# A change to a kernel

A Trainium2 kernel in raw Bass. Each change is traced through the code before it is run; then its result is given, and at the end why.

## The kernel

This version passes the check below. Parts that the changes do not touch are left out, as marked.

~~~python
from contextlib import ExitStack
import concourse.bacc as _bacc
import concourse.mybir as _mybir
import numpy as np
from concourse.bass_utils import run_bass_kernel_spmd as _run
def build(nc, A, out):
    import concourse.bass as bass
    from concourse import mybir
    ALU = mybir.AluOpType
    ACT = mybir.ActivationFunctionType
    AX = mybir.AxisListType
    F32 = mybir.dt.float32
    U32 = mybir.dt.uint32
    F16 = mybir.dt.float16
    P = 128
    E = 128
    B = A["x"].shape[1]
    T = 128
    GB = 4
# ... lines 20 to 22 left out
    DH = E // H
# ... lines 24 to 31 left out
    with ExitStack() as ctx:
# ... lines 33 to 36 left out
        ps = ctx.enter_context(nc.psum_tensor("bank", [P, 8, 512], F32))
        banks = [ps[:, i, :] for i in range(8)]
        X = sb("X", [P, B, E])
# ... lines 40 to 51 left out
        C = A["ctxT"].shape[2]
        NH = 16
        DX = E // NH
        QD = 4
        NQ = NH // QD
        KV = DX + 1
        cwq = sb("cwq", [P, E])
        cwqT = sb("cwqT", [P, E])
        cwkvT = sb("cwkvT", [P, 2 * DX])
        cwcT = sb("cwcT", [P, E])
        wks = sb("wks", [P, P // DX, DX])
        ident16, ones16 = sb("ident16", [P, P], F16), sb("ones16", [P, P], F16)
        iotaC = sb("iotaC", [P, C])
        thr, mult = sb("thr", [P, 1]), sb("mult", [P, 1])
        bmask = sb("bmask", [P, QD], F16)
        x1s = [sb(f"x1s{p}", [P, E]) for p in range(4)]
        ctxs = [sb(f"ctxs{p}", [P, C]) for p in range(4)]
        FW = E + C
        c_k, c_v = FW, FW + C
        Fs = [sb(f"Fs{p}", [P, FW]) for p in range(4)]
        mv9 = [sb(f"mv9{p}", [C, KV]) for p in range(4)]
        qs = [sb(f"qs{p}", [P, NQ, T], F16) for p in range(4)]
        top8 = sb("top8", [P, 8])
        idx8 = sb("idx8", [P, 8], U32)
        qhl = [sb(f"qhl{p}", [P, 2, T], F16) for p in range(2)]
        qtrip = nc.dram_tensor("qtrip", [4, 2, P, T], F16).ap()
        onehot = [sb(f"onehot{p}", [P, C], F16) for p in range(2)]
        src = [sb(f"src{p}", [P, C], F16) for p in range(4)]
        bd = [sb(f"bd{p}", [P, QD, C], F16) for p in range(4)]
        w9 = [sb(f"w9{p}", [C, 32]) for p in range(4)]
        outT = sb("outT", [P, QD * T])
        mx16 = [sb(f"mx16{p}", [P, NQ, 1 + QD], F16) for p in range(2)]
        Ex = [sb(f"Ex{p}", [C, NQ, QD * T]) for p in range(2)]
        rden = sb("rden", [P, NH])
        at = [sb(f"at{p}", [P, E]) for p in range(2)]
        aT = sb("aT", [P, E])
        r2 = [sb(f"r2{p}", [P, E]) for p in range(2)]
        st2 = sb("st2", [P, 6])
        mv2 = [sb(f"mv2{p}", [P, 2]) for p in range(2)]
        ln2 = sb("ln2", [P, 1])
        rs2 = [sb(f"rs2{p}", [P, 1]) for p in range(2)]
        MASK, TOPS = 96, 96 + 1 + QD
        c_y2, c_s, c_n, c_n1, c_lg, c_rk = 0, 128, 208, 288, 290, 306
        NE = A["rw"].shape[1]
        TOP = 4
        I = A["w1"].shape[2]
        NI = I // P
        N_TOK = B * T
# ... lines 100 to 114 stand in the diff
        WROW = I + NI * E + NI + E
        xs = nc.dram_tensor("xs", [LAST + P, ROW], F32).ap()
        ys = nc.dram_tensor("ys", [N_TOK * TOP, E], F32).ap()
        rw = sb("rw", [P, NE])
        rb = sb("rb", [P, NE])
        xrow = [sb(f"xrow{p}", [P, TOP, E + 4]) for p in range(4)]
        x2Tb = sb("x2Tb", [P, T])
        lgs = sb("lgs", [P, NE])
        rtops = sb("rtops", [P, 4, 8])
        ridx = sb("ridx", [P, 8], U32)
        onehots = sb("onehots", [P, TOP, NE])
        slotsel = sb("slotsel", [P, TOP, NE])
        chosen = sb("chosen", [P, NE], F16)
        before = sb("before", [P, NE], F16)
        slot_e = sb("slot_e", [P, NE])
        slots = [sb(f"slots{p}", [P, TOP], U32) for p in range(4)]
        results = sb("results", [P, B, TOP], U32)
        topl, gates = (sb(n, [P, B, TOP]) for n in ("topl", "gates"))
        gsum, grec = sb("gsum", [P, B]), sb("grec", [P, B])
        iotaE, baseE = sb("iotaE", [P, NE]), sb("baseE", [P, NE])
        upper16 = sb("upper16", [P, P], F16)
        pad = sb("pad", [P, RW])
        JT = N_TOK // P + 1
        steps128 = sb("steps128", [1, JT])
        tile_no = sb("tile_no", [1, NL_])
        ones_e, capE = sb("ones_e", [1, NE]), sb("capE", [P, NE])
        first_part = ExitStack()
        def passing(name, shape, dt=F32):
            return first_part.enter_context(nc.sbuf_tensor(name, shape, dt))
        xTg = [passing(f"xTg{p}", [P, GC]) for p in range(2)]
        ee, ll = (passing(n, [P, 3, GC]) for n in ("ee", "ll"))
        sg = [passing(f"sg{p}", [P, 3, GC]) for p in range(2)]
        k, q, N, dleaf, eK, eQ = (passing(n, [P, GC]) for n in ("k", "q", "N", "dleaf", "eK", "eQ"))
        v = [passing(f"v{p}", [P, GC]) for p in range(2)]
        dlev, wK, wQ = (passing(n, [P, NL, NB8]) for n in ("dlev", "wK", "wQ"))
        Kleaf, Qleaf = passing("Kleaf", [P, GC]), passing("Qleaf", [P, GC])
        Lk = [passing(f"Lk{l}", [P, GC]) for l in range(NL)]
        Rq = [passing(f"Rq{l}", [P, GC // 2] if l < 2 else [P, H, GC // 2]) for l in range(NL)]
        AT = [passing(f"AT{p}", [P, H, GB, T]) for p in range(2)]
        og, osq, lms, rms, on, r1 = (passing(n, [P, GC]) for n in ("og", "osq", "lms", "rms", "on", "r1"))
        st1 = passing("st1", [P, GB, 6])
        mv1 = passing("mv1", [P, GB, 2])
        ln1, rs1, nm1 = (passing(n, [P, GB]) for n in ("ln1", "rs1", "nm1"))
        first_part.close()
        count = sb("count", [1, NE])
        over = sb("over", [1, NE, JT])
        ntile, last_tile = sb("ntile", [1, NE]), sb("last_tile", [1, NE])
# ... lines 162 to 164 left out
        tile_row, tile_col = sb("tile_row", [1, NL_], U32), sb("tile_col", [1, NL_], U32)
        FB = 2
        NF = B // FB
        YB = 12
# ... lines 169 to 180 left out
        wcur = [expert_part(f"wcur{p}", [P, PAIR, WROW]) for p in range(WR)]
        xin = [expert_part(f"xin{p}", [P, PAIR, RW]) for p in range(XR)]
        xinT = [expert_part(f"xinT{p}", [P, PAIR * P]) for p in range(2)]
        hid = [expert_part(f"hid{p}", [P, PAIR, NI, P]) for p in range(2)]
        yout = [expert_part(f"yout{p}", [P, PAIR, E]) for p in range(WR)]
        second_part.close()
        yin = [sb(f"yin{p}", [P, FB, TOP * E]) for p in range(YB)]
        S = {}
        def s(name):
            if name not in S:
                S[name] = sem(name)
            return S[name]
        def pause(eng):
            eng.sem_inc(s("waits_over"), 1)
# ... lines 195 to 209 left out
        def there(i, c):
            return not isinstance(i, int) or 0 <= c < B
        def tiles_of(m):
            return NT - PAIR * (NP - 1) if isinstance(m, int) and m == NP - 1 else PAIR
        def sent(m):
            return 16 * sum(tiles_of(k) for k in range(m % WR, m + 1, WR))
# ... lines 216 to 220 left out
        def free(eng, name, n):
            if not (isinstance(n, int) and n < 1):
# ... lines 223 to 233 left out
        def _(sp):
# ... lines 235 to 252 left out
            def refetch(i, c):
                b, p = 4 * i + c, c % 4
                if isinstance(i, int) and b + 4 < FULL + 7:
                    sp.wait_ge(s("x1_ready"), (b + 4) // GB + 1)
                sp.wait_ge(s("F_ps"), b + 1)
                pause(sp)
                fetch(b + 4, p)
            def save(i, c):
                b, p = 4 * i + c, c % 4
                sp.wait_ge(s("x2_ready"), b + 1)
                pause(sp)
                sp.dma_start(Xf[:, bass.ds(b * E, E)], xrow[p][:, 0, 0:E]).then_inc(s(f"x2_saved{p}"), 16)
            def query_out(i, c):
                b, p = 4 * i + c, c % 4
                sp.wait_ge(s("qlo_ready"), b + 1)
                pause(sp)
                free(sp, "L2_ps", NQ * (b - 3))
                pause(sp)
                sp.dma_start(qtrip[p].rearrange("k p t -> p k t"), qhl[p % 2][:, :, :]).then_inc(s("q_out"), 16)
            def query_in(i, c):
                b, p = 4 * i + c, c % 4
                sp.wait_ge(s("q_out"), 16 * b + 16)
                pause(sp)
# ... lines 276 to 278 left out
            wall_parts = [(slice(0, I), w1v)] + [(slice(I + n * E, I + (n + 1) * E), w2v[n]) for n in range(NI)]
# ... lines 280 to 283 left out
            WALL_DMAS, WALL_FROM, WALL_STEPS = 4 * (1 + NI), B - 1, 5
# ... lines 285 to 287 left out
            def step(i, c):
# ... lines 289 to 296 left out
                if c == WALL_FROM and isinstance(i, int):
                    sp.wait_ge(s("x1_ready"), NG)
                    sp.dma_start(wall[:, :, 2 * I:2 * I + NI], A["b1T"]).then_inc(s("wall_in"), 16)
                    sp.dma_start(wall[:, :, 2 * I + NI:WROW], A["b2rep"]).then_inc(s("wall_in"), 16)
                if isinstance(i, int) and WALL_FROM <= c < WALL_FROM + WALL_STEPS:
# ... lines 302 to 312 left out
            with ExitStack() as regs:
                row = [regs.enter_context(sp.register(f"row{j}")) for j in range(PAIR)]
                def load(i, d):
                    m = XR * i + d
                    sp.reg_load(row, tile_row[0:1, bass.ds(PAIR * m, PAIR)])
                    if not (isinstance(i, int) and i < 1):
                        sp.wait_ge(s(f"y_out{d % WR}"), 16 * PAIR * (2 * i + d // WR - 1))
                        pause(sp)
                    for j in range(tiles_of(m)):
                        sp.dma_start(xin[d][:, j, :], xs[bass.ds(sp.snap(row[j], min_val=0, max_val=LAST), P), 0:RW]).then_inc(s(f"rows_in{d}"), 16)
                for d in range(XR):
                    load(0, d)
                with sp.Fori(1, ROUNDS - 1) as i:
                    for d in range(XR):
                        load(i, d)
                for d in range(XR):
                    load(ROUNDS - 1, d)
            sp.wait_ge(s("w_ready"), NP)
            sp.wait_ge(s("xinT_ready"), NP)
            sp.wait_ge(s("hid_ready"), NP)
            sp.wait_ge(s("y_ready"), NP)
            for d in range(XR):
                sp.wait_ge(s(f"rows_in{d}"), 16 * sum(tiles_of(m) for m in range(d, NP, XR)))
            for m in range(NP - WR, NP):
                sp.wait_ge(s(f"y_out{m % WR}"), sent(m))
# ... lines 338 to 352 left out
        def _(pool):
            n = 0
            def done(ins):
                nonlocal n
                n += 1
                ins.then_inc(s("pool_setup"), 1)
# ... lines 359 to 384 left out
            def level_decay(g):
                free(pool, "decay_exp", 2 * g)
                for l, h in enumerate(HALVES):
# ... lines 388 to 390 left out
                    ins = pool.tensor_tensor(dlev[:, l, :].rearrange("p (n m) -> p n m", m=m), mids, anchor, ALU.subtract)
                ins.then_inc(s("decays"), 1)
# ... lines 393 to 452 left out
                done(pool.memset(qs[p][MASK:MASK + 1, :, :], 1.0))
                done(pool.memset(src[p][MASK:P, :], 0.0))
                done(pool.memset(mv9[p][:, DX:KV], 1.0))
                done(pool.memset(w9[p][:, :], 0.0))
            setup_steps["cross"] = n
            for g in range(3, NG):
                first_part_step(g)
            words = xs.rearrange("n w -> (n w)").unsqueeze(1)
            def keys(i, c):
                b, p = 4 * i + c, c % 4
                pool.wait_ge(s("klo_ready"), b + 1)
                pool.wait_ge(s("aux_ready"), b + 1)
                free(pool, "L2_ps", NQ * (b - 3))
                pool.tensor_tensor(bd[p][0:TOPS, :, :], src[p][0:TOPS, :].unsqueeze(1).to_broadcast([TOPS, QD, C]),
                                   bmask[0:TOPS, :].unsqueeze(2).to_broadcast([TOPS, QD, C]), ALU.mult).then_inc(s("bd_ready"), 1)
            def scatter(i, c, paced=False):
                b, p = 4 * i + c, c % 4
                pool.wait_ge(s("row_to"), b + 1)
                pool.wait_ge(s("slots_ready"), b + 1)
                pause(pool)
                for r in range(TOP):
                    if paced and r == 1:
                        pool.wait_ge(s("mx_ready"), NQ * (b + 7) + 1)
                        pause(pool)
                    if paced and r == 2:
                        pool.wait_ge(s("x2_ready"), b + 4)
                        pause(pool)
                    if paced and r == 3:
                        pool.wait_ge(s("mx_ready"), NQ * (b + 7) + NQ)
                        pause(pool)
                    pool.indirect_dma_start(words, bass.IndirectOffsetOnAxis(ap=slots[p][:, r:r + 1], axis=0),
                                            xrow[p][:, r, 0:RW], None).then_inc(s(f"scattered{p}"), 16)
            def row_numbers(i, c):
                b, p, q = 4 * i + c, c % 4, i + c // 4
                if not (isinstance(q, int) and q < 1):
                    pool.wait_ge(s(f"scattered{p}"), 16 * TOP * q)
                pool.tensor_copy(xrow[p][:, :, E:RW].bitcast(U32), results[:, bass.ds(b, 1), :].rearrange("p b k -> p k b")).then_inc(s("row_to"), 1)
            def step(i, c):
                if there(i, c + 1):
                    keys(i, c + 1)
                if there(i, c - 6):
                    scatter(i, c - 6, there(i, c + 1))
                if there(i, c - 3):
                    row_numbers(i, c - 3)
            steps(pool, step)
            scatter(0, B - 1)
            def results_to_rows(i, d):
# ... lines 500 to 508 stand in the diff
            with pool.Fori(0, ROUNDS - 1) as i:
                for d in range(XR):
                    results_to_rows(i, d)
            for d in range(XR):
                results_to_rows(ROUNDS - 1, d)
            pool.wait_ge(s("table_steps"), GATE_STEPS)
            for f in BY_POOL:
                weigh_rows(pool, f).then_inc(s("weighed_by_pool"), 1)
        @block.tensor
        def _(pe):
            psU, psQ, psG, psV1 = banks[0], banks[1], banks[2], banks[0]
            psN, psL = banks[3:5], {2: banks[5], 3: banks[6]}
            psO, psM, psY, psW = banks[7], banks[7], banks[7], banks[7]
            HP = [slice(h * DH, (h + 1) * DH) for h in range(H)]
            def forgets(g):
                pe.wait_ge(s(f"xT_in{g % 2}"), 16 * (g // 2) + 16)
                free(pe, "v_ready", g)
                pe.matmul(psU[:, :], wk[:, :], xTg[g % 2][:, :], start=True, stop=True).then_inc(s("u_ps"), 1)
            def queries1(g):
                free(pe, "q_ready", g)
                pe.matmul(psQ[:, :], wq[:, :], xTg[g % 2][:, :], start=True, stop=True)
                pe.matmul(psG[:, :], wg[:, :], xTg[g % 2][:, :], start=True, stop=True).then_inc(s("qg_ps"), 1)
            def values1(g):
                pe.wait_ge(s("exps"), 2 * g + 1)
                for b in range(GB):
                    mm = pe.matmul(psV1[:, b * E:(b + 1) * E], xTg[g % 2][:, b * T:(b + 1) * T], wv[:, :], start=True, stop=True)
                mm.then_inc(s("v_ps"), 1)
            def near_levels(g):
                pe.wait_ge(s("keys_ready"), 4 * g + KEYS[1])
                pe.wait_ge(s("query_sides"), 4 * g + SIDES[1])
                free(pe, "taken", 3 * g)
                for b in range(GB):
                    for h in range(H):
                        pe.matmul(psN[h][0:64, b * 64:(b + 1) * 64], Lk[0][HP[h], b * T:b * T + 64], Rq[0][HP[h], b * 64:(b + 1) * 64], start=True, stop=True)
                for n in range(2):
                    rows = slice(64 * n, 64 * n + 32)
                    for b in range(GB):
                        for h in range(H):
                            mm = pe.matmul(psN[h][rows, 256 + b * 32:256 + (b + 1) * 32], Lk[1][HP[h], b * T + 64 * n:b * T + 64 * n + 32],
                                           Rq[1][HP[h], b * 64 + 32 * n:b * 64 + 32 * n + 32], start=True, stop=True)
                mm.then_inc(s("A_ps"), 1)
            def far_level(g, l):
                pe.wait_ge(s("keys_ready"), 4 * g + KEYS[l])
                pe.wait_ge(s("query_sides"), 4 * g + SIDES[l])
                free(pe, "taken", 3 * (g - 1) + TAKE[l])
                for b in range(GB):
                    out_ = psL[l][:, :].rearrange("p (h b t) -> p h b t", h=H, b=GB)[:, :, b, :]
                    mm = pe.matmul(out_, Lk[l][:, b * T:(b + 1) * T], Rq[l][:, :, b * 64:(b + 1) * 64], start=True, stop=True)
                mm.then_inc(s("A_ps"), 1)
            def leaves(g):
# ... lines 559 to 561 left out
                for b in range(GB):
                    for h in range(H):
                        c = slice(b * T, (b + 1) * T)
                        mm = pe.matmul(psN[h][:, c], Kleaf[HP[h], c], Qleaf[HP[h], c], start=True, stop=True)
                mm.then_inc(s("A_ps"), 1)
            def attended(g):
# ... lines 568 to 571 left out
                for b in range(GB):
                    for h in range(H):
                        mm = pe.matmul(psO[HP[h], b * T:(b + 1) * T], v[g % 2][:, b * E + h * DH:b * E + (h + 1) * DH], AT[g % 2][:, h, b, :], start=True, stop=True)
                mm.then_inc(s("o_ps"), 1)
# ... lines 576 to 578 left out
            def project_out(g):
                pe.wait_ge(s("on_ready"), g + 1)
                for b in range(GB):
                    mm = pe.matmul(psY[:, b * E:(b + 1) * E], on[:, b * T:(b + 1) * T], won[:, :], start=True, stop=True)
                mm.then_inc(s("y_ps"), 1)
# ... lines 584 to 592 left out
            psF, psQx, psB, psD, psL1, psV, psL2, psT = banks[0], banks[0][:, 384:512], banks[1], banks[2], banks[3], banks[4], banks[5:7], banks[7]
# ... lines 594 to 613 left out
            def maxrows(i, c):
# ... lines 615 to 617 left out
                for j in range(NQ):
                    mm = pe.matmul(psL2[0][MASK:TOPS, j * T:(j + 1) * T], mx16[p % 2][:, j, :], ident16[:, :], start=True, stop=True)
                mm.then_inc(s("M_ps"), 1)
            def logits(i, c, j):
# ... lines 622 to 624 left out
                for h in range(QD):
                    mm = pe.matmul(psL2[j % 2][0:C, h * T:(h + 1) * T], bd[p][0:TOPS, h, :], qs[p][0:TOPS, j, :], start=True, stop=True)
                mm.then_inc(s("L2_ps"), 1)
            def values(i, c, half):
# ... lines 629 to 631 left out
                for j in range(2 * half, 2 * half + 2):
                    mm = pe.matmul(psV[32 * j:32 * j + 32, :], w9[p][:, :], Ex[p % 2][:, j, :], start=True, stop=True)
                if half:
                    mm.then_inc(s("V_ps"), 1)
            def back(i, c):
# ... lines 637 to 641 left out
                for h in range(QD):
                    mm = pe.transpose(psB[:, h * P:(h + 1) * P], outT[:, h * T:(h + 1) * T], ident[:, :])
                return mm
# ... lines 645 to 736 left out
                if g >= 1:
                    attended(g - 1)
                queries1(g + 1)
                if g >= 1:
                    head_sums(g - 1)
                values1(g + 1)
                near_levels(g)
                if g >= 1:
                    project_out(g - 1)
            far_level(NG - 2, 3)
            far_level(NG - 2, 2)
            leaves(NG - 2)
            pe.wait_ge(s("pool_setup"), setup_steps["cross"])
            pe.wait_ge(s("wks_ready"), 1)
            pe.wait_ge(s("v_ready"), NG)
            pe.wait_ge(s("exps"), 2 * NG)
            front(0, 0)
            pe.sem_inc(s("bank_ps"), 1)
            attended(NG - 2)
            front(0, 1)
            scores(0, 0).then_inc(s("bank_ps"), 1)
            head_sums(NG - 2)
            queries(0, 0)
            near_levels(NG - 1)
            pe.wait_ge(s("select_steps"), 2)
            scores(0, 1)
            front(0, 2)
            selection(0, 0).then_inc(s("bank_ps"), 1)
            project_out(NG - 2)
            far_level(NG - 1, 3)
            far_level(NG - 1, 2)
            queries(0, 1)
            leaves(NG - 1)
            pe.wait_ge(s("select_steps"), 4)
            scores(0, 2)
            front(0, 3)
            selection(0, 1).then_inc(s("bank_ps"), 1)
            pe.wait_ge(s("taken"), 3 * NG)
            greatest(0, 0, 0)
            attended(NG - 1)
            for j in range(1, NQ):
                greatest(0, 0, j)
            queries(0, 2)
            head_sums(NG - 1)
            step(0, 1)
            project_out(NG - 1)
            steps(pe, step, first=2)
# ... lines 784 to 790 stand in the diff
                i, d = i + d // XR, d % XR
                m = XR * i + d
                pe.wait_ge(s(f"rows_in{d}"), 16 * PAIR * i + 16 * tiles_of(m))
                if not (isinstance(m, int) and m < 2):
                    pe.wait_ge(s("xinT_ready"), m - 1)
                for j in range(tiles_of(m)):
                    mm = pe.transpose(psX[d % 2][:, j * P:(j + 1) * P], xin[d][:, j, 0:E], ident[:, :])
                mm.then_inc(s("xinT_ps"), 1)
            def hidden(i, d):
                m = XR * i + d
                pe.wait_ge(s("xinT_ready"), m + 1)
                pe.wait_ge(s("w_ready"), m + 1)
                if not (isinstance(m, int) and m < 2):
# ... lines 804 to 810 stand in the diff
                pe.wait_ge(s("hid_ready"), m + 1)
                if not (isinstance(m, int) and m < 2):
                    pe.wait_ge(s("y_ready"), m - 1)
                for j in range(tiles_of(m)):
                    for c in range(NI):
                        mm = pe.matmul(psY3[d % 2][:, j * E:(j + 1) * E], hid[d % 2][:, j, c, :], wcur[d % WR][:, j, I + c * E:I + (c + 1) * E], start=(c == 0), stop=(c == NI - 1))
# ... lines 817 to 833 stand in the diff
            round_of(ROUNDS - 1)
            def expert_sum(f):
                if f in BY_ACT:
                    pe.wait_ge(s("weighed_by_act"), BY_ACT.index(f) + 1)
                elif f in BY_DVE:
                    pe.wait_ge(s("weighed_by_dve"), BY_DVE.index(f) + 1)
                else:
                    pe.wait_ge(s("weighed_by_pool"), BY_POOL.index(f) + 1)
                free(pe, "r3_ready", f - 3)
                for j in range(TOP):
                    mm = pe.matmul(banks[f % 4][:, 0:FB * E].rearrange("p (c e) -> p c e", c=FB), ident[:, :], yin[f % YB][:, :, j * E:(j + 1) * E],
                                   start=(j == 0), stop=(j == TOP - 1))
                mm.then_inc(s("sum_ps"), 1)
            def keep_busy():
                pe.matmul(banks[7][:, :], ident[:, :], X[:, 0:4, :].rearrange("p b e -> p (b e)"), start=True, stop=True)
            pe.wait_ge(s("xinT_ready"), NP)
            pe.wait_ge(s("hid_ready"), NP)
            pe.wait_ge(s("y_ready"), NP)
            for m in range(NP - WR, NP):
                pe.wait_ge(s(f"y_out{m % WR}"), sent(m))
                keep_busy()
                keep_busy()
            for n in range(4):
                keep_busy()
            for f in range(NF):
                expert_sum(f)
        @block.scalar
        def _(act):
            psU, psV1, psM, psW = banks[0], banks[0], banks[7], banks[7]
            act.preload_act_table_set("natural_log_exp_and_others")
            def forget_exp(g):
                act.wait_ge(s("u_ps"), g + 1)
                free(act, "k_ready", g)
                act.activation(ee[:, 0, :], psU[:, :], ACT.Exp, scale=-1.0, bias=ndelta[:, 0:1]).then_inc(s("exps"), 1)
            def query_exp(g):
                act.wait_ge(s("qg_ps"), g + 1)
                act.activation(ee[:, 1:3, :], ps[:, 1:3, :], ACT.Exp, scale=-1.0).then_inc(s("exps"), 1)
            def logs(g):
                act.wait_ge(s("capped"), 2 * g + 2)
                free(act, "scanned", g)
                act.activation(ll[:, :, :], ee[:, :, :], ACT.Ln, bias=1.0).then_inc(s("logs_ready"), 1)
            def sigmoids(g):
                act.wait_ge(s("logs_ready"), g + 1)
                free(act, "og_ready", g - 1)
                act.activation(sg[g % 2][:, :, :], ll[:, :, :], ACT.Exp, scale=-1.0).then_inc(s("sig_ready"), 1)
            def value_copy(g):
                act.wait_ge(s("v_ps"), g + 1)
# ... lines 881 to 894 left out
            def near_take(g):
# ... lines 896 to 898 left out
                for n in range(2):
                    rows = slice(64 * n, 64 * n + 32)
                    ins = act.activation(AT[g % 2][rows, :, :, 64 * n + 32:64 * n + 64], ps[rows, 3:5, 256:384].rearrange("p h (b t) -> p h b t", b=GB), ACT.Copy)
                ins.then_inc(s("near_taken"), 1)
# ... lines 903 to 915 left out
            def normal1(g):
                act.wait_ge(s("norm_steps"), 4 * g + 4)
                for b in range(GB):
                    ins = act.activation(X[:, g * GB + b, :], r1[:, b * E:(b + 1) * E], ACT.Identity, scale=rs1[:, b:b + 1], bias=nm1[:, b:b + 1])
                ins.then_inc(s("x1_ready"), 1)
# ... lines 921 to 931 left out
            psF, psQx, psV, psL2, psT = banks[0], banks[0][:, 384:512], banks[4], banks[5:7], banks[7]
# ... lines 933 to 947 left out
            def queries(i, c):
                b, p = 4 * i + c, c % 4
                act.wait_ge(s("Qx_ps"), b + 1)
                if not (isinstance(i, int) and b < 2):
# ... lines 952 to 968 left out
            def turned(i, c):
                b, p = 4 * i + c, c % 4
                act.wait_ge(s("aT_ps"), b + 1)
                free(act, "mv2_ready", b)
                act.activation(aT[:, :], psT[:, 0:E], ACT.Copy).then_inc(s("aT_ready"), 1)
# ... lines 974 to 978 left out
            def step(i, c, between=None):
# ... lines 980 to 986 left out
                    weights(i, c - 1, 0)
                if there(i, c - 4):
                    scales(i, c - 4)
                if there(i, c - 3):
                    turned(i, c - 3)
                if there(i, c - 1):
                    weights(i, c - 1, 1)
                if there(i, c + 3):
                    front(i, c + 3)
                if there(i, c - 4):
                    route(i, c - 4)
                if between is not None:
                    between(NG - 1)
                if there(i, c - 1):
                    weights(i, c - 1, 2)
                    weights(i, c - 1, 3)
            for g in range(NG - 1):
                if g >= 1:
                    squares(g - 1)
                forget_exp(g + 1)
                query_exp(g + 1)
                if g >= 1:
                    head_scales(g - 1)
                logs(g + 1)
                near_take(g)
                sigmoids(g + 1)
                value_copy(g + 1)
                leaf_exp(g + 1)
                if g >= 1:
                    scales1(g - 1)
                level_exp(g + 1)
                if g == NG - 2:
                    front(0, 0)
                if g >= 1:
                    normal1(g - 1)
            squares(NG - 2)
            front(0, 1)
            head_scales(NG - 2)
            queries(0, 0)
            near_take(NG - 1)
            front(0, 2)
            queries(0, 1)
            scales1(NG - 2)
            front(0, 3)
            normal1(NG - 2)
            squares(NG - 1)
            head_scales(NG - 1)
# ... lines 1034 to 1040 stand in the diff
            act.activation(gates[:, :, :].rearrange("p b k -> p (b k)"), gates[:, :, :].rearrange("p b k -> p (b k)"), ACT.Exp).then_inc(s("gates1"), 1)
            act.preload_act_table_set("gelu_and_others")
            def turned(i, d):
                m = XR * i + d
                act.wait_ge(s("xinT_ps"), m + 1)
                if not (isinstance(m, int) and m < 2):
                    act.wait_ge(s("hid_ps"), m - 1)
                cols = slice(0, tiles_of(m) * P)
                act.activation(xinT[d % 2][:, cols], psX[d % 2][:, cols], ACT.Copy).then_inc(s("xinT_ready"), 1)
            def hidden(i, d):
                m = XR * i + d
                act.wait_ge(s("hid_ps"), m + 1)
                if not (isinstance(m, int) and m < 2):
# ... lines 1054 to 1060 stand in the diff
                for d in range(XR):
                    if not isinstance(i, int) or XR * i + d + LEAD_X - 1 < NP:
                        turned(i, d + LEAD_X - 1)
# ... lines 1064 to 1072 stand in the diff
            round_of(ROUNDS - 1)
            act.preload_act_table_set("natural_log_exp_and_others")
            def scales3(f):
                act.wait_ge(s("mv3_ready"), f + 1)
                free(act, "rs3_ready", f - 1)
                act.activation(ln3[f % 2][:, :], mv3[f % 4][:, :, 1], ACT.Ln, bias=EPS).then_inc(s("ln3_ready"), 1)
                act.wait_ge(s("ln3_ready"), f + 1)
                act.activation(rs3[f % 4][:, :], ln3[f % 2][:, :], ACT.Exp, scale=-0.5).then_inc(s("rs3_ready"), 1)
            def normal3(f):
                act.wait_ge(s("nm3_ready"), f + 1)
                if f >= 4:
                    act.wait_ge(s(f"out{f % 4}"), 16 * (f // 4))
                for c in range(FB):
                    ins = act.activation(o3[f % 4][:, c, :], r3[f % 4][:, c, :], ACT.Identity, scale=rs3[f % 4][:, c:c + 1], bias=nm3[f % 4][:, c:c + 1])
                ins.then_inc(s("x3_ready"), 1)
            def weigh(f):
                act.wait_ge(s(f"y_in{f % YB}"), 16 * (f // YB) + 16)
                for c in range(FB):
                    for j in range(TOP):
                        y = yin[f % YB][:, c, j * E:(j + 1) * E]
                        ins = act.activation(y, y, ACT.Copy, scale=gates[:, FB * f + c, j:j + 1])
                ins.then_inc(s("weighed_by_act"), 1)
            act.wait_ge(s("gates_ready"), 1)
            for f in BY_ACT:
                weigh(f)
            for f in range(NF + 1):
                if f < NF:
                    scales3(f)
                if f >= 1:
                    normal3(f - 1)
        @block.vector
        def _(dve):
            psQ, psL, psO, psY = banks[1], {2: banks[5], 3: banks[6]}, banks[7], banks[7]
            HP = [slice(h * DH, (h + 1) * DH) for h in range(H)]
            dve.wait_ge(s("delta_in"), 16)
            dve.tensor_scalar(ndelta[:, :], delta[:, :], -1.0, None, ALU.mult).then_inc(s("ndelta_ready"), 1)
            dve.memset(restart[:, :], 1.0).then_inc(s("dve_setup"), 1)
            dve.wait_ge(s("dve_setup"), 1)
            dve.memset(restart[:, :].rearrange("p (b t) -> p b t", t=T)[:, :, 0:1], 0.0).then_inc(s("dve_setup"), 1)
            dve.memset(before[:, :], 0.0).then_inc(s("before_ready"), 1)
            for t in (*AT, *Rq[2:]):
                dve.memset(t[:, :, :, :] if t in AT else t[:, :, :], 0.0).then_inc(s("dve_setup"), 1)
            for t in Lk[2:]:
                dve.memset(t[:, :], 0.0).then_inc(s("dve_setup"), 1)
            dve.memset(headsum[:, :], 0.0).then_inc(s("dve_setup"), 1)
            dve.wait_ge(s("dve_setup"), dve_setup["zeros"] - 2)
            for h in range(H):
# ... lines 1120 to 1138 left out
            def level_queries(g, l):
# ... lines 1140 to 1149 left out
                for hd in range(H):
                    out_ = Rq[l][HP[hd], hd, :].rearrange("p (n m r) -> p n m r", m=m, r=LEAF)
                    ins = dve.tensor_tensor(out_, Q4[HP[hd]], w4[HP[hd]], ALU.mult)
                return ins
            def level_take(g, l):
# ... lines 1155 to 1163 left out
                pause(dve)
                dve.copy_predicated(dst, msk, src).then_inc(s("taken"), 1)
            def leaf_take(g):
# ... lines 1167 to 1171 left out
                pause(dve)
# ... lines 1173 to 1184 left out
            def moments(g):
                dve.wait_ge(s("norm_steps"), 4 * g + 1)
                for b in range(GB):
                    ins = dve.bn_stats(st1[:, b, :], r1[:, b * E:(b + 1) * E])
                ins.then_inc(s("norm_steps"), 1)
            def combined(g):
                dve.wait_ge(s("norm_steps"), 4 * g + 2)
                pause(dve)
                for b in range(GB):
                    ins = dve.bn_aggr(mv1[:, b, :], st1[:, b, :])
                ins.then_inc(s("norm_steps"), 1)
# ... lines 1196 to 1210 left out
            psF, psQx, psB, psD, psL1 = banks[0], banks[0][:, 384:512], banks[1], banks[2], banks[3]
            def normal(i, c):
                b, p, q = 4 * i + c, c % 4, i + c // 4
                dve.wait_ge(s("rs2_ready"), b + 1)
                if not (isinstance(q, int) and q < 1):
# ... lines 1216 to 1237 left out
            def best_score(i, c):
                b = 4 * i + c
                free(dve, "select_steps", 2 * b)
                pause(dve)
                dve.max(top8[:, :], psD[:, c_s:c_s + C]).then_inc(s("select_steps"), 1)
            def best_index(i, c):
                b = 4 * i + c
                dve.wait_ge(s("select_steps"), 2 * b + 1)
                pause(dve)
# ... lines 1247 to 1251 left out
            def step(i, c, between={}):
# ... lines 1253 to 1255 left out
                pause(dve)
# ... lines 1257 to 1298 left out
                if tail:
                    dve.wait_ge(s("tail_steps"), 2 * tail_n + 2)
                    pause(dve)
                    dve.bn_aggr(mv2[tail_p % 2][:, :], st2[:, :]).then_inc(s("mv2_ready"), 1)
                if route:
                    dve.wait_ge(s("lgs_ready"), route_n + 1)
                    pause(dve)
# ... lines 1306 to 1311 left out
                if route:
                    dve.wait_ge(s("route_steps"), 3 * route_n + 1)
                    pause(dve)
# ... lines 1315 to 1396 left out
            pause(dve)
# ... lines 1398 to 1400 left out
            best_onehot(0, 1)
            moments(NG - 2)
            level_take(NG - 1, 2)
            queries(0, 1)
            combined(NG - 2)
            leaf_take(NG - 1)
            key_rest(0, 3)
            shift(NG - 2)
            maxima(0, 0, 0)
            gated(NG - 1)
            for j in range(1, NQ):
                maxima(0, 0, j)
            dve.wait_ge(s("baseE_ready"), 1)
            spread_tail = {0: {1: head_norm}, 1: {0: residual, 2: moments}, 2: {0: combined}, 4: {0: shift}}
            for c in range(FULL - 1):
                step(0, c, spread_tail.get(c, {}))
            steps(dve, step, REST - 4, FULL - 1)
            psC = banks[0]
            chain = 0
            def then(ins):
                nonlocal chain
                chain += 1
                ins.then_inc(s("table_steps"), 1)
                dve.wait_ge(s("table_steps"), chain)
            dve.wait_ge(s("count_ps"), 1)
            then(dve.tensor_copy(count[:, :], psC[0:1, 0:NE]))
            then(dve.tensor_tensor(over[:, :, :], count[:, :].unsqueeze(2).to_broadcast([1, NE, JT]), steps128[:, :].unsqueeze(1).to_broadcast([1, NE, JT]), ALU.is_gt))
            then(dve.tensor_reduce(ntile[:, :], over[:, :, :], AX.X, ALU.add))
            then(dve.tensor_tensor_scan(last_tile[:, :], ones_e[:, :], ntile[:, :], 0.0, ALU.mult, ALU.add))
            then(dve.tensor_tensor(padf[:, :], count[:, :], capE[0:1, :], ALU.add))
            then(dve.tensor_copy(pad_at[:, :], padf[:, :]))
            for lo, hi in ((0, FIRST_TILES), (FIRST_TILES, NL_)):
                n, part = hi - lo, slice(lo, hi)
                then(dve.tensor_tensor(past[:, part, :], tile_no[:, part].unsqueeze(2).to_broadcast([1, n, NE]), last_tile[:, :].unsqueeze(1).to_broadcast([1, n, NE]), ALU.is_ge))
                then(dve.tensor_reduce(expert[:, part], past[:, part, :], AX.X, ALU.add))
                then(dve.tensor_tensor(past[:, part, :], past[:, part, :], ntile[:, :].unsqueeze(1).to_broadcast([1, n, NE]), ALU.mult))
                then(dve.tensor_reduce(done_t[:, part], past[:, part, :], AX.X, ALU.add))
                then(dve.tensor_tensor(rowf[:, part], tile_no[:, part], done_t[:, part], ALU.subtract))
                then(dve.tensor_scalar(rowf[:, part], rowf[:, part], float(P), None, ALU.mult))
                then(dve.tensor_scalar(colf[:, part], expert[:, part], float(CAP), None, ALU.mult))
                then(dve.tensor_tensor(rowf[:, part], rowf[:, part], colf[:, part], ALU.add))
                then(dve.tensor_scalar(tile_row[:, part], rowf[:, part], float(LAST), None, ALU.min))
                then(dve.tensor_scalar(tile_col[:, part], expert[:, part], float(NE - 1), float(WROW), ALU.min, ALU.mult))
                dve.sem_inc(s("tables"), 1)
            dve.wait_ge(s("top_saved"), B // 4)
            dve.tensor_tensor(gates[:, :, :], topl[:, :, :], topl[:, :, 0:1].to_broadcast([P, B, TOP]), ALU.subtract).then_inc(s("gates0"), 1)
            dve.wait_ge(s("gates1"), 1)
# ... lines 1448 to 1454 stand in the diff
                col = [regs.enter_context(dve.register(f"col{j}")) for j in range(PAIR)]
                def expert_weights(i, d):
                    m = XR * i + d
                    dve.reg_load(col, tile_col[0:1, bass.ds(PAIR * m, PAIR)])
                    for j in range(tiles_of(m)):
                        ins = dve.tensor_copy(wcur[d % WR][:, j, :], wrow[:, bass.ds(dve.snap(col[j], min_val=0, max_val=(NE - 1) * WROW), WROW)])
                    ins.then_inc(s("w_ready"), 1)
                def results_out(i, d):
                    m = XR * i + d
                    dve.wait_ge(s("result_ps"), m + 1)
                    if not (isinstance(m, int) and m < WR):
                        dve.wait_ge(s(f"y_out{d % WR}"), 16 * PAIR * (2 * i + d // WR))
                    dve.wait_ge(s("w_ready"), m + 1)
                    n = tiles_of(m)
                    dve.tensor_tensor(yout[d % WR][:, 0:n, :], psY3[d % 2][:, 0:n * E].rearrange("p (j e) -> p j e", j=n), wcur[d % WR][:, 0:n, 2 * I + NI:WROW], ALU.add).then_inc(s("y_ready"), 1)
                def round_of(i):
                    for d in range(XR):
                        results_out(i, d)
                        if not isinstance(i, int) or XR * i + d + WR < NP:
                            dve.wait_ge(s("y_ready"), XR * i + d + 1)
                            expert_weights(i, d + WR)
                for d in range(WR):
                    expert_weights(0, d)
                round_of(0)
                with dve.Fori(1, ROUNDS - 1) as i:
                    round_of(i)
                round_of(ROUNDS - 1)
            for p in range(4):
                dve.wait_ge(s(f"x2_saved{p}"), 16 * (B // 4))
            assert chain == GATE_STEPS
            dve.sem_inc(s("gates_ready"), 1)
            def gather(f):
                dve.wait_ge(s("sum_ps"), f + 1)
                free(dve, "x3_ready", f - 3)
                dve.tensor_tensor(r3[f % 4][:, :, :], banks[f % 4][:, 0:FB * E].rearrange("p (c e) -> p c e", c=FB), X[:, FB * f:FB * f + FB, :], ALU.add).then_inc(s("r3_ready"), 1)
            def stats(f):
                dve.wait_ge(s("r3_ready"), f + 1)
                for c in range(FB):
                    ins = dve.bn_stats(st3[f % 2][:, c, :], r3[f % 4][:, c, :])
                ins.then_inc(s("st3_ready"), 1)
            def spread(f):
                dve.wait_ge(s("st3_ready"), f + 1)
                pause(dve)
                for c in range(FB):
                    ins = dve.bn_aggr(mv3[f % 4][:, c, :], st3[f % 2][:, c, :])
                ins.then_inc(s("mv3_ready"), 1)
            def shift3(f):
                dve.wait_ge(s("rs3_ready"), f + 1)
                for c in range(FB):
                    ins = dve.tensor_scalar(nm3[f % 4][:, c:c + 1], mv3[f % 4][:, c, 0:1], rs3[f % 4][:, c:c + 1], -1.0, ALU.mult, ALU.mult)
                ins.then_inc(s("nm3_ready"), 1)
# ... lines 1506 to 1517 left out
def layout(I):
    f = lambda a: np.ascontiguousarray(a)
    x = np.asarray(I["x"])
    B, T, E = x.shape
# ... lines 1522 to 1534 left out
def kernel(**inputs):
    laid = layout(inputs)
    B, T, E = np.asarray(inputs["x"]).shape
# ... lines 1538 to 1544 left out
~~~

## The check

Each version is built for the chip and then run in the instruction-level simulator with its race detector on. The run must end, and the outputs must be finite and agree with the reference within bounds. A version can fail by a data race, a semaphore race, a deadlock, NaN or inf, wrong values, a read of memory that it has not written, or a refusal by the build. The simulator fills memory that was never written with NaN and refuses most reads of bytes that still belong to an earlier tile.

## Change 1, to the kernel above

~~~diff
--- before.py
+++ after.py
@@ -100,15 +100,16 @@
         CAP = N_TOK + P
         LAST = NE * CAP
         NT = N_TOK * TOP // P + NE - 1
-        PAIR = 2
+        PAIR = 4
         NP = (NT + PAIR - 1) // PAIR
-        XR, WR = 8, 4
+        XR, WR = 6, 3
         ROUNDS = NP // XR
-        LEAD_X, LEAD_W = 4, 2
-        FIRST_TILES = 24
+        LEAD_X, LEAD_W = 2, 1
+        FIRST_TILES = 28
         PAD_STEPS = 6
         GATE_STEPS = PAD_STEPS + 2 * 10 + 3
         NL_ = NP * PAIR
+        assert NP % XR == 0 and XR % WR == 0
         ROW = 192
         RW = E + 1
         NOWHERE = 1 << 20
@@ -500,9 +501,6 @@
                 m = XR * i + d
                 pool.wait_ge(s("y_ready"), m + 1)
                 pause(pool)
-                if not (isinstance(m, int) and m + 1 == NP):
-                    pool.wait_ge(s("result_ps"), m + 2)
-                    pause(pool)
                 for j in range(tiles_of(m)):
                     pool.indirect_dma_start(ys, bass.IndirectOffsetOnAxis(ap=xin[d][:, j, E:RW].bitcast(U32), axis=0), yout[d % WR][:, j, :], None,
                                             bounds_check=N_TOK * TOP - 1, oob_is_err=False).then_inc(s(f"y_out{d % WR}"), 16)
@@ -784,7 +782,7 @@
             psC = banks[0]
             pe.wait_ge(s("before_ready"), B + 1)
             pe.matmul(psC[:, 0:NE], ones16[:, :], before[:, :], start=True, stop=True).then_inc(s("count_ps"), 1)
-            psX, psH, psY3 = banks[0:2], banks[2:4], banks[4:6]
+            psX, psH, psY3 = banks[0:2], banks[2:6], banks[6:8]
             pe.wait_ge(s("E_ready"), NQ * B)
             pe.wait_ge(s("tables"), 1)
             def turn_in(i, d):
@@ -804,7 +802,7 @@
                     pe.wait_ge(s("hid_ready"), m - 1)
                 for j in range(tiles_of(m)):
                     for c in range(NI):
-                        mm = pe.matmul(psH[d % 2][:, (j * NI + c) * P:(j * NI + c + 1) * P], wcur[d % WR][:, j, c * P:(c + 1) * P], xinT[d % 2][:, j * P:(j + 1) * P], start=True, stop=True)
+                        mm = pe.matmul(psH[2 * (d % 2) + j // 2][:, (j % 2 * NI + c) * P:(j % 2 * NI + c + 1) * P], wcur[d % WR][:, j, c * P:(c + 1) * P], xinT[d % 2][:, j * P:(j + 1) * P], start=True, stop=True)
                 mm.then_inc(s("hid_ps"), 1)
             def outputs(i, d):
                 m = XR * i + d
@@ -817,17 +815,14 @@
                 mm.then_inc(s("result_ps"), 1)
             def round_of(i, first=0):
                 for d in range(first, XR):
-                    outputs(i, d)
                     if not isinstance(i, int) or XR * i + d + LEAD_X < NP:
                         turn_in(i, d + LEAD_X)
                     if not isinstance(i, int) or XR * i + d + LEAD_W < NP:
                         hidden(i, d + LEAD_W)
+                    outputs(i, d)
             turn_in(0, 0)
             turn_in(0, 1)
             hidden(0, 0)
-            turn_in(0, 2)
-            hidden(0, 1)
-            turn_in(0, 3)
             round_of(0)
             with pe.Fori(1, ROUNDS - 1) as i:
                 round_of(i)
@@ -1034,7 +1029,7 @@
             for c in range(1, FULL - 1):
                 step(0, c, {4: scales1, 6: normal1}.get(c))
             steps(act, step, first=FULL - 1)
-            psX, psH = banks[0:2], banks[2:4]
+            psX, psH = banks[0:2], banks[2:6]
             act.wait_ge(s("table_steps"), PAD_STEPS)
             pad_rows(act, 1)
             act.wait_ge(s("gates0"), 1)
@@ -1054,7 +1049,7 @@
                     act.wait_ge(s("result_ps"), m - 1)
                 for j in range(tiles_of(m)):
                     for c in range(NI):
-                        ins = act.activation(hid[d % 2][:, j, c, :], psH[d % 2][:, (j * NI + c) * P:(j * NI + c + 1) * P], ACT.Gelu,
+                        ins = act.activation(hid[d % 2][:, j, c, :], psH[2 * (d % 2) + j // 2][:, (j % 2 * NI + c) * P:(j % 2 * NI + c + 1) * P], ACT.Gelu,
                                              bias=wcur[d % WR][:, j, 2 * I + c:2 * I + c + 1])
                 ins.then_inc(s("hid_ready"), 1)
             def round_of(i):
@@ -1064,9 +1059,6 @@
                     if not isinstance(i, int) or XR * i + d + LEAD_W - 1 < NP:
                         hidden(i, d + LEAD_W - 1)
             turned(0, 0)
-            turned(0, 1)
-            hidden(0, 0)
-            turned(0, 2)
             round_of(0)
             with act.Fori(1, ROUNDS - 1) as i:
                 round_of(i)
@@ -1448,7 +1440,7 @@
             then(dve.tensor_reduce(gsum[:, :], gates[:, :, :], AX.X, ALU.add))
             then(dve.reciprocal(grec[:, :], gsum[:, :]))
             then(dve.tensor_tensor(gates[:, :, :], gates[:, :, :], grec[:, :].unsqueeze(2).to_broadcast([P, B, TOP]), ALU.mult))
-            psY3 = banks[4:6]
+            psY3 = banks[6:8]
             wrow = wall[:, :, :].rearrange("p e w -> p (e w)")
             dve.wait_ge(s("wall_in"), 16 * (4 * (1 + NI) + 2))
             with ExitStack() as regs:
~~~

### Trace

1. Hunks in order.
   - Constants: PAIR 2→4, XR/WR 8/4→6/3, LEAD_X/LEAD_W 4/2→2/1, FIRST_TILES 24→28, plus an assert. These resize `wcur`, `xin`, `xinT`, `hid`, `yout` and the per-slot semaphores `rows_in{d}` and `y_out{d}`.
   - Pool: the wait `result_ps >= m + 2` and its pause leave `results_to_rows`.
   - PE: psH becomes banks 2–5 and psY3 banks 6–7; `hidden` gets a new psH index; `outputs` moves to the end of each trip; the prologue shrinks.
   - ACT: psH becomes banks 2–5, same new index, shorter prologue.
   - DVE: psY3 becomes banks 6–7.

2. Sizes. The column plan `c_lg, c_rk = 290, 306` suggests NE = 16. The old index filled one 512-column bank with PAIR*NI = 4 blocks of 128, so NI = 2, I = 256 and WROW = 642. B is not printed. With B = 32, NT = 128+15 = 143, the old NP = 72 = 8*9, and the new NP = 36 = 6*6, so ROUNDS = 6. The assert holds with these values, and NL_ stays 144. The last m holds 143-140 = 3 tiles.

3. Space. The new expert part, apart from `wall`, in bytes per partition is: wcur 12*2568 = 30816, xin 24*516 = 12384, xinT 4096, hid 8192, yout 6144, sum 61632. It was 39040. `yin` reuses that area with 49152, so the peak rises by at most 22592. Lines 33–36, 40–51, 162–164 and 169–180 are left out, so no full total can be formed. A rough sum of the visible buffers plus `wall` lands somewhat below the ≈208 KiB that the Trainium skill's SBUF page gives as usable. This stays a residual risk.

4. Is a table entry read before it is written? `load` does `reg_load` before its `y_out` wait. Round 0 reads tiles 0–23. load(1,0), m = 6, reads tiles 24–27 ahead of any wait, and FIRST_TILES = 28 covers exactly those. load(1,1) reads 28–31, but follows load(1,0)'s wait `y_out0 >= 64`. That count needs pool's scatter of m = 0, hence `y_ready` 1, which DVE issues after both table parts and their `then` waits. Ordered. The wait for the first part on SP is in left-out lines, but its first increment now covers all of round 0.

5. Slot counts. XR/WR is 2 before and after, so the literal 2 in `16 * PAIR * (2 * i + d // WR - 1)` still fits. For m = 6 (i=1, d=0) it is 64, meaning m = 0 has left. For m = 22 (i=3, d=4, slot 1) it is 64*(6+1-1) = 384: the uses m = 1,4,7,10,13,16, six of them. In `results_out`, m = 22 waits 64*7, adding m = 19. Scatter m+3 starts only after `results_out(m+3)` has seen scatter m complete, so two generations never share a `y_out` semaphore in flight. `rows_in{d}` has one generation per slot because a reload follows `y_out`. No wait can be met by the wrong increments.

6. Parity and modulus. XR = 6 is even, and a multiple of 3. So `hidden(i, d + 1)` with d+1 = 6 uses psH pair 0 and wcur 0, agreeing with m = 6i+6. `turn_in` normalises i and d. `expert_weights(i, d + 3)` reaches d = 8, slot 2, also m mod 3. The final dynamic round i = 4 reaches at most m = 32; only the integer last round handles m = 35 with three tiles.

7. Can the new order deadlock? PE runs T0 T1 H0, then (T2 H1 O0), (T3 H2 O1)… ACT runs t0, then (t1 h0), (t2 h1)… H0 needs t0; T2 needs `xinT_ready` 1; H1 needs t1, which needs T1; O0 needs h0, which needs H0. Middle trip: T(m+1) needs t(m-1); H(m) needs t(m) and h(m-2); O(m-1) needs h(m-1). ACT's t(m+1) needs T(m+1) and H(m-1), while h(m) needs H(m) and O(m-2), all earlier on PE. DVE writes weights m+3 after `results_out(m)`, which needs O(m); H(m+3) comes after O(m+1) on PE. O(m) needs `y_ready` m-1, supplied by `results_out(m-2)`. At the end the guards stop T and H at 35, and t and h at 35 too. Every edge points backward.

8. PSUM. With j = 0..3, the index `2 * (d % 2) + j // 2` gives banks 2,3 for even m and 4,5 for odd m; columns `(j % 2 * NI + c) * P` end at 512. psX takes 4*128 = 512 columns, psY3 likewise. H(m) waits `hid_ready >= m - 1`, so ACT has left that pair. T and O carry matching waits on `xinT_ready` and `y_ready`. Groups in a psY3 bank run one after another, so clearing bits at the next group's start does not harm finished sums.

9. Do banks 4–7 still belong to attention readers? H1 first writes bank 4, O0 bank 6, O1 bank 7. PE has waited for `before_ready` B+1, `E_ready` NQ*B and `tables` 1, and H1 waits on ACT's `xinT_ready` 2. `E_ready` NQ*B covers the exponentials out of bank 6, while t0/t1 sit on ACT's FIFO queue behind its copies from banks 4 and 7. The final routing on DVE depends on the last attention output as well. `keep_busy` writes bank 7 only after `y_ready` NP, hence after DVE's last psY3 read.

10. The removed pool wait. Does scatter m still see its data? `yout` is written before `y_ready` m+1. The index column of `xin[d]` landed before T(m), which waited `rows_in`, and T(m) precedes H, h, O and `y_ready` m+1. The removed wait named m+1's matmuls, which neither write `yout[m % 3]` nor `xin` slot m. It did not order scatter m against scatter m+1 either. It was pacing.

11. Reuse of buffers. `expert_weights(m+3)` follows `results_out(m)` and its `y_ready` wait; `result_ps` m+1 implies PE's and ACT's reads of that slot are done. `hid` is guarded by `result_ps >= m - 1`, `xinT` by `hid_ps >= m - 1`. SP's closing waits on all five counters and `sent(m)` precede the loads into `yin` over the larger area.

12. Weighing. The riskiest new access is the `reg_load` of tiles 24–27, closed by `FIRST_TILES = 28`; next is scatter without `result_ps`, closed by `y_ready` m+1. Left open are the SBUF total and four registers per `reg_load`, on which the Trainium skill does not say. No printed line leads to a failure, so a pass is expected.

Verdict before the run: it passes the check (chance of passing: 77 in 100).

### Result

The version passed the check. It also gave the right result on a Trainium2 chip.

## Why change 1 passed

A near version failed with a data race:

~~~text
RaceCondition: Single-core race (core 0)
READ(tile_row) without proper synchronization with prior op WRITE(tile_row) which is DVE instruction #1089, but this READ is only synchronized with DVE instructions through #1080.
Prior Instruction I-8675 : DVE TensorScalarPtr wait:S[table_steps]>=24 out=[dt.uint32@tile_row_set+24:[[144, 1], [1, 120]]] in=[dt.float32@rowf_set+24:[[144, 1], [1, 120]], 67584] op0=AluOpType.min reverse0=False op1=AluOpType.bypass reverse1=False apply_transpose=False is_tensor_scalar_addr=False is_scalar_tensor_tensor=False is_tensor_tensor_scan=False negate_second_output=False  update:S[table_steps]++1
[cut]
~~~

From that version to this one:

~~~diff
--- before.py
+++ after.py
@@ -106,5 +106,5 @@
         ROUNDS = NP // XR
         LEAD_X, LEAD_W = 2, 1
-        FIRST_TILES = 24
+        FIRST_TILES = 28
         PAD_STEPS = 6
         GATE_STEPS = PAD_STEPS + 2 * 10 + 3
~~~

The likeliest place to break is SP's prefetch of row numbers. In `load`, the line `sp.reg_load(row, tile_row[0:1, bass.ds(PAIR * m, PAIR)])` stands before the `y_out` wait. With `PAIR = 4` and `XR = 6`, round 0 reads tiles 0–23, and `load(1, 0)`, m = 6, reads tiles 24–27 with no wait of its own in front. Only `load(1, 0)`'s wait, `16 * PAIR * (2 * 1 + 0 - 1)` = 64, orders later loads behind the whole table: it needs scatter 0, which needs `y_ready` 1, which DVE issues after both table parts.

So the first part must hold 7 * 4 = 28 tiles, and `FIRST_TILES = 28` does. The near version had 24. Its message names the second part's write, `tile_row_set+24` with 120 elements (24 + 120 = 144), at `table_steps` >= 24 = 6 + 10 + 8. The read was synchronized only through #1080, nine instructions earlier, likely the end of the first part. The reader is cut; likely it is this `reg_load`, since no other printed line reads `tile_row`.

Before the change, 24 sufficed: m = 8 read tiles 16–17. The rule is the message's: a read must be ordered after the write of those bytes.

The trace in hindsight. Step 4 decided it: it found the unguarded read of tiles 24–27 and closed it with `FIRST_TILES = 28`, the one line by which the near version differs. The message's 24 + 120 = 144 agrees with step 2's `NL_`, which had been inferred with B unprinted. The result settles the doubts of steps 3 and 12: the space fits and the four-register `reg_load` builds. The removed Pool wait of step 10 raised no race in the run. Step 3's total, step 4's first `tables` wait on SP and step 9's last readers of banks 4 to 7 rested on left-out lines.

To carry over. When a change to tile grouping or ring depth moves how far a loader reads before its first wait, recount the entries read by then, including the load issued just ahead of that wait, against the part of the table published first.
